# A change to a kernel

A Trainium2 kernel in Tile for eight cores. Each change is traced through the code before it is run; then its result is given, and at the end why.

## The inputs

From the reference program:

~~~python
kernel_name = 'mk_adj_resnorm_d4_adj_256_d4dc5c'
~~~

The reference program's inputs, by name, type and shape, before any split over the cores:

~~~text
x: bfloat16 [4096, 256]
adj: bfloat16 [4096, 4096]
L0_gnn_Wqkv: bfloat16 [256, 768]
L0_gnn_bqkv: bfloat16 [768]
L0_gnn_Wout: bfloat16 [256, 256]
L0_gnn_bout: bfloat16 [256]
L0_gnn_graph_bias: bfloat16 [1, 1, 1]
L1_gnn_W: bfloat16 [256, 256]
L1_gnn_a: bfloat16 [512]
L2_gnn_W: bfloat16 [256, 256]
L2_gnn_b: bfloat16 [256]
L3_gnn_W: bfloat16 [256, 256]
~~~

## The kernel

This version passes the check below.

~~~python
from concourse import bass, mybir, masks
BF = mybir.dt.bfloat16
F32 = mybir.dt.float32
I32 = mybir.dt.int32
ALU = mybir.AluOpType
ACTF = mybir.ActivationFunctionType
AX = mybir.AxisListType
EPS = 1e-5
D_LO, D_HI = 1e-25, 1e30
AB_HI = 30.0
T = 4
R = 8
KV = 516
GROUP = [list(range(R))]
def input_shard_spec():
    return {"adj": (("core_a", "core_b", "hbm"), None)}
def kernel(tc, ins, outs):
    nc = tc.nc
    pid = nc.sync.partition_id()
    pidv = nc.vector.partition_id()
    out = outs[0]
    with tc.sbuf_pool(name="keep", bufs=1) as keep, tc.sbuf_pool(name="work", bufs=2) as work:
        ET = mybir.EngineType
        early = tc.manual_schedule(engines={ET.PE, ET.Activation, ET.DVE, ET.Pool, ET.SP})
        early.__enter__()
        nc.scalar.preload_act_table_set("natural_log_exp_and_others")
        xo = keep.tile([128, T, 256], BF, name="xo")
        nc.sync.dma_start(out=xo[:], in_=ins["x"][bass.ds(pid * 512, 512), :].rearrange("(t p) d -> p t d", p=128))
        wqkv = keep.tile([128, 2, 768], BF, name="wqkv")
        bqk = keep.tile([128, 4], BF, name="bqk")
        bvr = keep.tile([1, 256], BF, name="bvr")
        gb = keep.tile([128, 1], BF, name="gb")
        ident = keep.tile([128, 128], BF, name="ident")
        qblk = keep.tile([128, 2, T, 2, 128], BF, name="qblk")
        a12 = keep.tile([128, 2, 2], BF, name="a12")
        a12s = keep.tile([128, 4], BF, name="a12s")
        bias0 = keep.tile([128, 256], BF, name="bias0")
        bias2 = keep.tile([128, 256], BF, name="bias2")
        wout = keep.tile([128, 2, 256], BF, name="wout")
        w1 = keep.tile([128, 2, 260], BF, name="w1")
        w2n = keep.tile([128, 2, 256], BF, name="w2n")
        w3 = keep.tile([128, 2, 256], BF, name="w3")
        eps = keep.tile([128, 1], F32, name="eps")
        nc.vector.memset(eps[:], EPS)
        onesc = keep.tile([128, 1], BF, name="onesc")
        nc.vector.memset(onesc[:], 1.0)
        onesr = keep.tile([1, 128], BF, name="onesr")
        nc.vector.memset(onesr[:], 1.0)
        bqkf = keep.tile([128, 4], F32, name="bqkf")
        gbf = keep.tile([128, 1], F32, name="gbf")
        adjT = [keep.tile([128, R, 512], BF, name=f"adjT{t}") for t in range(T)]
        kvs = [keep.tile([128, KV], BF, name=f"kvs{t}") for t in range(T)]
        kva = [keep.tile([128, R, KV], BF, name=f"kva{t}") for t in range(T)]
        s1 = [keep.tile([128, 259], BF, name=f"s1_{t}") for t in range(T)]
        e1 = [keep.tile([128, R, 260], BF, name=f"e1_{t}") for t in range(T)]
        s2 = [keep.tile([128, 258], BF, name=f"s2_{t}") for t in range(T)]
        s3 = [keep.tile([128, 256], BF, name=f"s3_{t}") for t in range(T)]
        s4 = [keep.tile([128, 256], BF, name=f"s4_{t}") for t in range(T)]
        cb = keep.tile([128, 512], F32, name="cb")
        eb = keep.tile([128, 512], BF, name="eb")
        xb = keep.tile([128, T, 256], F32, name="xb")
        xn = keep.tile([128, T, 256], BF, name="xn")
        x2p = keep.tile([128, T, 256], F32, name="x2p")
        deg = keep.tile([128, T], F32, name="deg")
        dinv = keep.tile([128, T], F32, name="dinv")
        dinv2 = keep.tile([128, T], F32, name="dinv2")
        av = keep.tile([128, T], F32, name="av")
        w2T = keep.tile([128, 2, 256], BF, name="w2T")
        wa1r = keep.tile([128, 2, 2, 128], BF, name="wa1r")
        bad = keep.tile([128, T], F32, name="bad")
        flag = keep.tile([1, 1], I32, name="flag")
        shared = [a[:] for g in (kva, e1) for a in g]
        adjq = ins["adj"].rearrange("(q p) c -> q p c", p=128)
        outv = out[:, :].rearrange("(r t p) f -> t p r f", r=R, p=128)
        def gather(dst, src, cc, k):
            dst = dst[:, :, 0:src.shape[-1]]
            inc = cc.remote_dma_broadcast_einops(dst, src[:], remote_sem=cc.sems[k], repeat="R p f -> S p R f")
            cc.wait_inc(cc.sems[k], inc, acquire=[dst])
        def rsqrt(o, i, bias):
            nc.scalar.activation(o, i, ACTF.Ln, bias=bias)
            nc.scalar.activation(o, o, ACTF.Exp, scale=-0.5)
        def ln_tiles():
            return work.tile([128, 6], F32, name="st"), work.tile([128, 2], F32, name="mv"), work.tile([128, 1], F32, name="rs")
        def layernorm(src_ap, dst):
            st, mv, rs = ln_tiles()
            nc.vector.bn_stats(out=st[:], in_=src_ap)
            nc.vector.bn_aggr(out=mv[:], in_=st[:])
            rsqrt(rs[:], mv[:, 1:2], eps[:])
            nc.vector.tensor_scalar(out=dst, in0=src_ap, scalar1=mv[:, 0:1], scalar2=rs[:], op0=ALU.subtract, op1=ALU.mult)
        def transposed_stages(psum, src_bf):
            tp = psum.tile([128, 2, 128], BF, name="xtp", tag="ep", bufs=1)
            for k in range(2):
                nc.tensor.transpose(tp[:, k, :], src_bf[:, k * 128:(k + 1) * 128], ident[:])
            yield
            xt = work.tile([128, 2, 128], BF, name="xt")
            nc.scalar.copy(xt[:], tp[:])
            return xt
        def transposed(psum, src_bf, tag="ep"):
            tp = psum.tile([128, 2, 128], BF, name="xtp", tag=tag, bufs=2 if tag == "tp" else 1)
            for k in range(2):
                nc.tensor.transpose(tp[:, k, :], src_bf[:, k * 128:(k + 1) * 128], ident[:])
            xt = work.tile([128, 2, 128], BF, name="xt")
            nc.scalar.copy(xt[:], tp[:])
            return xt
        def accumulators(psa):
            return [psa.tile([128, 512], F32, name="accs", tag=f"accs{q}", bufs=1) for q in range(T)]
        def l0_head(acc, t, slow):
            a4 = acc[:, 0:260].rearrange("p (h c) -> p h c", h=4)
            den = work.tile([128, 4], F32, name="den")
            nc.vector.tensor_copy(den[:], a4[:, :, 64])
            rc = work.tile([128, 4], F32, name="rc")
            nc.vector.reciprocal(rc[:], den[:])
            o = work.tile([128, 4, 64], BF, name="o")
            nc.vector.tensor_tensor(out=o[:], in0=a4[:, :, 0:64], in1=rc[:].unsqueeze(2).to_broadcast([128, 4, 64]), op=ALU.mult)
            if not slow:
                nc.vector.tensor_copy(deg[:, t:t + 1], acc[:, 260:261])
            return den, o
        def l0_epilogue(ps, den, o, t, slow, cc):
            ot = yield from transposed_stages(ps, o[:].rearrange("p h c -> p (h c)"))
            yield
            py = ps.tile([128, 256], F32, name="py", tag="ep", bufs=1)
            for k in range(2):
                nc.tensor.matmul(py[:], lhsT=ot[:, k, :], rhs=wout[:, k, :], start=(k == 0), stop=(k == 1))
            yield
            y = work.tile([128, 256], F32, name="y")
            nc.vector.tensor_tensor(out=y[:], in0=py[:], in1=xb[:, t, :], op=ALU.add)
            st, mv, rs = ln_tiles()
            nc.vector.bn_stats(out=st[:], in_=y[:])
            nc.vector.bn_aggr(out=mv[:], in_=st[:])
            yield
            yield
            rsqrt(rs[:], mv[:, 1:2], eps[:])
            yield
            nc.vector.tensor_scalar(out=xn[:, t, :], in0=y[:], scalar1=mv[:, 0:1], scalar2=rs[:], op0=ALU.subtract, op1=ALU.mult)
            yield
            x1T = yield from transposed_stages(ps, xn[:, t, :])
            yield
            pw = ps.tile([128, 258], F32, name="pw", tag="ep", bufs=1)
            for k in range(2):
                nc.tensor.matmul(pw[:], lhsT=x1T[:, k, :], rhs=w1[:, k, 0:258], start=(k == 0), stop=False, skip_group_check=True)
            for k in range(2):
                nc.tensor.matmul(pw[:, 256:258], lhsT=x1T[:, k, :], rhs=w1[:, k, 258:260], start=False, stop=(k == 1), skip_group_check=True)
            yield
            if slow:
                nc.vector.tensor_copy(av[:, t:t + 1], pw[:, 256:257])
                nc.vector.tensor_copy(s1[t][:, 0:256], pw[:, 0:256])
                nc.vector.memset(s1[t][:, 256:257], 1.0)
            else:
                B = work.tile([128, 1], F32, name="B")
                nc.scalar.activation(B[:], pw[:, 257:258], ACTF.Exp)
                nc.scalar.copy(s1[t][:, 256:257], B[:])
                nc.vector.tensor_scalar(out=s1[t][:, 0:256], in0=pw[:, 0:256], scalar1=B[:], scalar2=None, op0=ALU.mult)
            nc.vector.tensor_copy(s1[t][:, 257:258], pw[:, 257:258])
            nc.vector.tensor_tensor(out=s1[t][:, 258:259], in0=pw[:, 257:258], in1=s1[t][:, 257:258], op=ALU.subtract)
            gather(e1[t], s1[t], cc, 4 + t)
            if not slow:
                ok = work.tile([128, 6], F32, name="ok")
                nc.vector.tensor_copy(ok[:, 4:6], pw[:, 256:258])
                yield
                pb = ps.tile([128, 128], F32, name="pb", tag="ep", bufs=1)
                for k in range(2):
                    for x in range(2):
                        nc.tensor.matmul(pb[:], lhsT=wa1r[:, k, x, :], rhs=x1T[:, k, :], start=(k == 0 and x == 0), stop=(k == 1 and x == 1))
                yield
                c = slice(t * 128, (t + 1) * 128)
                nc.scalar.activation(eb[:, c], pb[:], ACTF.Exp, scale=-0.8)
                nc.vector.tensor_scalar(out=cb[:, c], in0=pb[:], scalar1=-0.8, scalar2=None, op0=ALU.mult)
                yield
                nc.gpsimd.tensor_tensor(out=ok[:, 4:6], in0=ok[:, 4:6], in1=ok[:, 4:6], op=ALU.mult)
                nc.gpsimd.tensor_scalar(out=ok[:, 4:6], in0=ok[:, 4:6], scalar1=AB_HI * AB_HI, scalar2=None, op0=ALU.is_lt)
                hi = work.tile([128, 4], F32, name="hi")
                nc.gpsimd.tensor_scalar(out=hi[:], in0=den[:], scalar1=D_HI, scalar2=None, op0=ALU.is_lt)
                nc.gpsimd.tensor_scalar(out=ok[:, 0:4], in0=den[:], scalar1=D_LO, scalar2=None, op0=ALU.is_gt)
                nc.gpsimd.tensor_tensor(out=ok[:, 0:4], in0=ok[:, 0:4], in1=hi[:], op=ALU.mult)
                nc.gpsimd.tensor_tensor(out=ok[:, 0:2], in0=ok[:, 0:2], in1=ok[:, 2:4], op=ALU.mult)
                nc.gpsimd.tensor_tensor(out=ok[:, 0:2], in0=ok[:, 0:2], in1=ok[:, 4:6], op=ALU.mult)
                nc.gpsimd.tensor_tensor(out=ok[:, 0:1], in0=ok[:, 0:1], in1=ok[:, 1:2], op=ALU.mult)
                nc.gpsimd.tensor_scalar(out=bad[:, t:t + 1], in0=ok[:, 0:1], scalar1=-1.0, scalar2=1.0, op0=ALU.mult, op1=ALU.add)
            yield
        def l1_epilogue(ps, acc, t, cc):
            rc = work.tile([128, 1], F32, name="rc1")
            nc.vector.reciprocal(rc[:], acc[:, 256:257])
            y = work.tile([128, 256], F32, name="y")
            nc.vector.scalar_tensor_tensor(out=y[:], in0=acc[:, 0:256], scalar=rc[:], in1=xn[:, t, :], op0=ALU.mult, op1=ALU.add)
            st, mv, rs = ln_tiles()
            nc.vector.bn_stats(out=st[:], in_=y[:])
            nc.vector.bn_aggr(out=mv[:], in_=st[:])
            yield
            rsqrt(rs[:], mv[:, 1:2], eps[:])
            yield
            nc.vector.tensor_scalar(out=xn[:, t, :], in0=y[:], scalar1=mv[:, 0:1], scalar2=rs[:], op0=ALU.subtract, op1=ALU.mult)
            yield
            x2T = transposed(ps, xn[:, t, :], "tp")
            yield
            pz = ps.tile([128, 256], F32, name="pz", tag=("acc", "ep")[t % 2], bufs=1)
            for k in range(2):
                nc.tensor.matmul(pz[:], lhsT=x2T[:, k, :], rhs=w2T[:, k, :], start=(k == 0), stop=(k == 1))
            yield
            nc.vector.tensor_scalar(out=s2[t][:, 0:256], in0=pz[:], scalar1=dinv2[:, t:t + 1], scalar2=None, op0=ALU.mult)
            nc.gpsimd.tensor_copy(s2[t][:, 256:258], bad[:, t:t + 1].to_broadcast([128, 2]))
            gather(kva[t], s2[t], cc, 8 + t)
            nc.gpsimd.tensor_tensor(out=x2p[:, t, :], in0=xn[:, t, :], in1=bias2[:], op=ALU.add)
            yield
        def l2_epilogue(ps, acc, t, cc):
            y = work.tile([128, 256], F32, name="y")
            nc.vector.scalar_tensor_tensor(out=y[:], in0=acc[:, 0:256], scalar=dinv2[:, t:t + 1], in1=x2p[:, t, :], op0=ALU.mult, op1=ALU.add)
            st, mv, rs = ln_tiles()
            nc.vector.bn_stats(out=st[:], in_=y[:])
            nc.vector.bn_aggr(out=mv[:], in_=st[:])
            rsqrt(rs[:], mv[:, 1:2], eps[:])
            nc.vector.tensor_scalar(out=xn[:, t, :], in0=y[:], scalar1=mv[:, 0:1], scalar2=rs[:], op0=ALU.subtract, op1=ALU.mult)
            yield
            yield
            yield
            yield
            x3T = transposed(ps, xn[:, t, :], "tp")
            yield
            yield
            pz = ps.tile([128, 256], F32, name="pz", tag=("acc", "ep")[t % 2], bufs=1)
            for k in range(2):
                nc.tensor.matmul(pz[:], lhsT=x3T[:, k, :], rhs=w3[:, k, :], start=(k == 0), stop=(k == 1))
            nc.vector.tensor_scalar(out=s3[t][:], in0=pz[:], scalar1=dinv[:, t:t + 1], scalar2=None, op0=ALU.mult)
            gather(e1[t], s3[t], cc, 12 + t)
            yield
        def l3_epilogue(ps, acc, t, cc):
            hr = work.tile([128, 256], F32, name="hr")
            nc.scalar.activation(hr[:], acc[:, 0:256], ACTF.Relu, scale=dinv[:, t:t + 1])
            y = work.tile([128, 256], F32, name="y")
            nc.vector.tensor_tensor(out=y[:], in0=hr[:], in1=xn[:, t, :], op=ALU.add)
            layernorm(y[:], s4[t][:])
            gather(kva[t], s4[t], cc, 16 + t)
            nc.sync.dma_start(out=outv[t], in_=kva[t][:, :, 0:256])
            yield
        def propagate(ps, psa, src, epilogue, cc, active, advance, middle=None):
            acc = accumulators(psa)
            def part(t, q, last=False):
                for r in range(R):
                    nc.tensor.matmul(acc[q][:, 0:256], lhsT=adjT[t][:, r, q * 128:(q + 1) * 128], rhs=src[t][:, r, 0:256], start=(t == 0 and r == 0), stop=(t == T - 1 and r == R - 1))
                    if r % 4 == 3:
                        advance()
            for t, q in ((0, 0), (0, 1), (1, 0), (1, 1), (0, 2), (0, 3)):
                part(t, q)
            if middle:
                middle()
            for q in range(T):
                if q >= 2:
                    part(1, q)
                for t in range(2, T):
                    part(t, q)
                active.append(epilogue(ps, acc[q], q, cc))
        def sum_flags(ps):
            pfl = ps.tile([1, R], F32, name="pfl", tag="ep", bufs=1)
            for t in range(T):
                nc.tensor.matmul(pfl[:], lhsT=onesc[:], rhs=kva[t][:, :, 256], start=(t == 0), stop=(t == T - 1))
            fl = work.tile([1, 1], F32, name="fl")
            nc.vector.tensor_reduce(out=fl[:], in_=pfl[:], op=ALU.add, axis=AX.X)
            nc.vector.tensor_copy(flag[:], fl[:])
        def tail_layers(ps, psa, cc, active, advance, middle=None):
            propagate(ps, psa, kva, l2_epilogue, cc, active, advance)
            propagate(ps, psa, e1, l3_epilogue, cc, active, advance, middle)
            while active:
                advance()
        def slow_path():
            with (tc.psum_pool(name="ps", bufs=2) as ps, tc.psum_pool(name="psa", bufs=1) as psa,
                  tc.sbuf_pool(name="slow", bufs=1) as sl,
                  tc.collective(replica_groups=GROUP, shared_outs=shared, sems=20) as cc):
                na = sl.tile([128, R, T, 128], BF, name="na")
                mk = sl.tile([128, R, T, 128], BF, name="mk")
                s = sl.tile([128, T, R, 128], F32, name="s")
                p = sl.tile([128, T, R, 128], BF, name="p")
                ones = sl.tile([128, 128], BF, name="ones")
                nc.vector.memset(ones[:], 1.0)
                def chunks():
                    for t in range(T):
                        for g in (0, 4):
                            yield t, g, s[:, t, g:g + 4, :], na[:, g:g + 4, t, :], mk[:, g:g + 4, t, :]
                def masked(sc, mc, big):
                    pen = sl.tile([128, 4, 128], F32, name="pen", bufs=2)
                    nc.vector.tensor_scalar(out=pen[:], in0=mc, scalar1=big, scalar2=-big, op0=ALU.mult, op1=ALU.add)
                    nc.vector.tensor_tensor(out=sc, in0=sc, in1=mc, op=ALU.mult)
                    nc.vector.tensor_tensor(out=sc, in0=sc, in1=pen[:], op=ALU.add)
                def softmax_sum(acc_ap, rhs):
                    m = sl.tile([128, 1], F32, name="m")
                    flat = s[:].rearrange("p t r c -> p (t r c)")
                    nc.vector.tensor_reduce(out=m[:], in_=flat, op=ALU.max, axis=AX.X)
                    nm = sl.tile([128, 1], F32, name="nm")
                    nc.vector.tensor_scalar(out=nm[:], in0=m[:], scalar1=-1.0, scalar2=None, op0=ALU.mult)
                    for t in range(T):
                        nc.scalar.activation(p[:, t], s[:, t], ACTF.Exp, bias=nm[:])
                    for t in range(T):
                        tp = ps.tile([128, R, 128], BF, name="ptp", tag="tp")
                        for r in range(R):
                            nc.tensor.transpose(tp[:, r, :], p[:, t, r, :], ident[:])
                        pT = sl.tile([128, R, 128], BF, name="pT", bufs=2)
                        nc.vector.tensor_copy(pT[:], tp[:])
                        for r in range(R):
                            nc.tensor.matmul(acc_ap, lhsT=pT[:, r, :], rhs=rhs(t, r), start=(t == 0 and r == 0), stop=(t == T - 1 and r == R - 1), skip_group_check=True)
                def drain(gen):
                    for _ in gen:
                        pass
                for t in range(T):
                    gather(kva[t], kvs[t], cc, t)
                for q in range(T):
                    nc.sync.dma_start(out=na[:].rearrange("p r t c -> p (r t c)"), in_=adjq[q])
                    nc.vector.tensor_scalar(out=mk[:], in0=na[:], scalar1=0.0, scalar2=None, op0=ALU.not_equal)
                    o4 = sl.tile([128, 260], F32, name="o4")
                    for hd in range(4):
                        pr, hh = hd // 2, hd % 2
                        for t, g, sc, nac, mc in chunks():
                            S = psa.tile([128, 4, 128], F32, name="Sq", tag="accs0")
                            for r in range(4):
                                nc.tensor.matmul(S[:, r, :], lhsT=qblk[:, pr, q, hh, :], rhs=kva[t][:, g + r, pr * 128:(pr + 1) * 128], start=True, stop=True, skip_group_check=True)
                            gba = sl.tile([128, 4, 128], F32, name="gba", bufs=2)
                            nc.vector.tensor_scalar(out=gba[:], in0=nac, scalar1=gbf[:], scalar2=None, op0=ALU.mult)
                            nc.vector.scalar_tensor_tensor(out=sc, in0=S[:], scalar=0.125, in1=gba[:], op0=ALU.mult, op1=ALU.add)
                            masked(sc, mc, 1e9)
                        acc = psa.tile([128, 512], F32, name="acch", tag="accs1")
                        softmax_sum(acc[:, 0:65], lambda t, r: kva[t][:, r, 256 + hd * 65:256 + (hd + 1) * 65])
                        nc.vector.tensor_copy(o4[:, hd * 65:(hd + 1) * 65], acc[:, 0:65])
                    den, o = l0_head(o4, q, True)
                    drain(l0_epilogue(ps, den, o, q, True, cc))
                bf = sl.tile([128, T, R, 2], F32, name="bf")
                for t in range(T):
                    nc.vector.tensor_copy(bf[:, t], e1[t][:, :, 257:259])
                for q in range(T):
                    nc.sync.dma_start(out=na[:].rearrange("p r t c -> p (r t c)"), in_=adjq[q])
                    nc.vector.tensor_scalar(out=mk[:], in0=na[:], scalar1=0.0, scalar2=None, op0=ALU.is_gt)
                    own = mk[:, bass.ds(pidv, 1), q, :]
                    nc.vector.tensor_tensor(out=own, in0=own, in1=ident[:].unsqueeze(1), op=ALU.max)
                    for t, g, sc, nac, mc in chunks():
                        S = psa.tile([128, 4, 128], F32, name="bq", tag="accs0")
                        for r in range(4):
                            for x in range(2):
                                dg = sl.tile([128, 128], BF, name="dg", bufs=2)
                                nc.vector.tensor_scalar(out=dg[:], in0=ident[:], scalar1=bf[:, t, g + r, x:x + 1], scalar2=None, op0=ALU.mult)
                                nc.tensor.matmul(S[:, r, :], lhsT=ones[:], rhs=dg[:], start=(x == 0), stop=(x == 1), skip_group_check=True)
                        z = sl.tile([128, 4, 128], F32, name="z", bufs=2)
                        nc.vector.tensor_scalar(out=z[:], in0=S[:], scalar1=av[:, q:q + 1], scalar2=None, op0=ALU.add)
                        nc.vector.scalar_tensor_tensor(out=sc, in0=z[:], scalar=0.2, in1=z[:], op0=ALU.mult, op1=ALU.max)
                        masked(sc, mc, 9e15)
                    acc = psa.tile([128, 512], F32, name="acch", tag="accs1")
                    softmax_sum(acc[:, 0:257], lambda t, r: e1[t][:, r, 0:257])
                    h1 = sl.tile([128, 257], F32, name="h1", tag=f"h1_{q}")
                    nc.vector.tensor_copy(h1[:], acc[:, 0:257])
                    drain(l1_epilogue(ps, h1, q, cc))
                active = []
                def advance():
                    for a in list(active):
                        drain(a)
                        active.remove(a)
                tail_layers(ps, psa, cc, active, advance)
        with tc.psum_pool(name="ps", bufs=2) as ps, tc.collective(replica_groups=GROUP, shared_outs=shared, sems=20) as cc:
            psa_open = tc.psum_pool(name="psa", bufs=1, reuse_waits="tile")
            with tc.sbuf_pool(name="m0p", bufs=1) as m0p:
                m0 = [m0p.tile([128, R, 512], BF, name=f"m0_{t}") for t in range(T)]
                fac = {}
                def factors(t):
                    bb = work.tile([128, R], F32, name="bb", tag=f"bb{t}", bufs=1)
                    nc.vector.tensor_tensor(out=bb[:], in0=e1[t][:, :, 257], in1=e1[t][:, :, 258], op=ALU.add)
                    Ff = work.tile([128, R], F32, name="Ff", tag=f"Ff{t}", bufs=1)
                    nc.scalar.activation(Ff[:], bb[:], ACTF.Exp, scale=-0.8)
                    lf = work.tile([128, R], F32, name="lf", tag=f"lf{t}", bufs=1)
                    nc.vector.tensor_scalar(out=lf[:], in0=bb[:], scalar1=-0.8, scalar2=None, op0=ALU.mult)
                    fac[t] = (Ff, lf)
                with tc.sbuf_pool(name="l0", bufs=1) as l0, tc.psum_pool(name="pss", bufs=2) as pss:
                    anat = [l0.tile([128, R, T, 128], BF, name="anat", tag="anat", bufs=2) for q in range(T)]
                    def load_adj(eng, q):
                        eng.dma_start(out=anat[q][:].rearrange("p r t c -> p (r t c)"), in_=adjq[q])
                    nc.scalar.dma_start(out=wqkv[:], in_=ins["L0_gnn_Wqkv"].rearrange("(k p) n -> p k n", p=128))
                    with nc.allow_non_contiguous_dma(reason="small vectors"):
                        nc.scalar.dma_start(out=bqk[:], in_=ins["L0_gnn_bqkv"][0:512].rearrange("(c p) -> p c", p=128))
                        nc.scalar.dma_start(out=bvr[:], in_=ins["L0_gnn_bqkv"][512:768].rearrange("(o n) -> o n", o=1))
                        nc.scalar.dma_start(out=gb[:], in_=ins["L0_gnn_graph_bias"].rearrange("a b c -> a (b c)").to_broadcast([128, 1]))
                    load_adj(nc.sync, 0)
                    masks.make_identity(nc, ident[:])
                    nc.gpsimd.memset(qblk[:], 0.0)
                    for t in range(T):
                        nc.vector.memset(kvs[t][:, 256:516].rearrange("p (h c) -> p h c", h=4)[:, :, 64:65], 1.0)
                    xoT = l0.tile([128, 2, 512], BF, name="xoT")
                    for k in range(2):
                        tp = ps.tile([128, 512], BF, name="tp0", tag="tp")
                        for t in range(T):
                            nc.tensor.transpose(tp[:, t * 128:(t + 1) * 128], xo[:, t, k * 128:(k + 1) * 128], ident[:])
                        (nc.vector.tensor_copy if k == 0 else nc.scalar.copy)(xoT[:, k, :], tp[:])
                    nc.vector.tensor_copy(bqkf[:], bqk[:])
                    nc.vector.tensor_copy(gbf[:], gb[:])
                    steps = [(q, t) for q in range(T) for t in range(T)]
                    items = [(q, t, r) for (q, t) in steps for r in range(0, R, 2)]
                    tps, ees, nzs, mms, Ss, pes, pms, accs = {}, {}, {}, {}, {}, {}, {}, {}
                    def b_transpose(n):
                        if n < len(steps):
                            q, t = steps[n]
                            tps[n] = ps.tile([128, R, 128], BF, name="tpa", tag="tp")
                            for r in range(R):
                                nc.tensor.transpose(tps[n][:, r, :], anat[q][:, r, t, :], ident[:])
                    def b_copy(n):
                        if n < len(steps):
                            q, t = steps[n]
                            nc.vector.tensor_copy(adjT[t][:, :, q * 128:(q + 1) * 128], tps[n][:])
                    def b_exp(n):
                        if n < len(steps):
                            ees[n] = l0.tile([128, R, 128], BF, name="ee", bufs=2)
                            nc.scalar.activation(ees[n][:], tps[n][:], ACTF.Exp, scale=gbf[:])
                    def b_nonzero(n):
                        if n < len(steps):
                            q, t = steps[n]
                            nzs[n] = l0.tile([128, R, 128], BF, name="nz", bufs=2)
                            nc.vector.tensor_scalar(out=nzs[n][:], in0=adjT[t][:, :, q * 128:(q + 1) * 128], scalar1=0.0, scalar2=None, op0=ALU.not_equal)
                    def b_mask(n):
                        if n < len(steps):
                            mms[n] = l0.tile([128, R, 128], BF, name="mm", bufs=2)
                            nc.vector.tensor_tensor(out=mms[n][:], in0=ees.pop(n)[:], in1=nzs.pop(n)[:], op=ALU.mult)
                    def b_mask1(n):
                        q, t = steps[n]
                        qc = slice(q * 128, (q + 1) * 128)
                        nc.gpsimd.tensor_scalar(out=m0[t][:, :, qc], in0=adjT[t][:, :, qc], scalar1=0.0, scalar2=None, op0=ALU.is_gt)
                    def own_mask1(n):
                        q, t = steps[n]
                        if t == q:
                            own = m0[t][:, bass.ds(pidv, 1), q * 128:(q + 1) * 128]
                            nc.vector.tensor_tensor(out=own, in0=own, in1=ident[:].unsqueeze(1), op=ALU.max)
                    def scores(n):
                        if n < len(items):
                            q, t, r = items[n]
                            Ss[n] = pss.tile([128, 2, 4, 128], F32, name="S", tag="S", bufs=2)
                            for i in range(2):
                                for pr in range(2):
                                    nc.tensor.matmul(Ss[n][:, i, 2 * pr:2 * pr + 2, :], lhsT=kva[t][:, r + i, pr * 128:(pr + 1) * 128], rhs=qblk[:, pr, q, :, :], start=True, stop=True, skip_group_check=True)
                    def expo(n):
                        pes[n] = l0.tile([128, 2, 4, 128], BF, name="pe", bufs=3)
                        nc.scalar.activation(pes[n][:], Ss.pop(n)[:], ACTF.Exp, scale=0.125)
                    def mask(n):
                        q, t, r = items[n]
                        pms[n] = l0.tile([128, 2, 4, 128], BF, name="pm", bufs=4)
                        nc.vector.tensor_tensor(out=pms[n][:], in0=pes.pop(n)[:], in1=mms[n // 4][:, r:r + 2, :].unsqueeze(2).to_broadcast([128, 2, 4, 128]), op=ALU.mult)
                    def values(n):
                        q, t, r = items[n]
                        if t == 0 and r == 0:
                            accs[q] = ps.tile([128, 261], F32, name="acc", tag="acc", bufs=1)
                        acc, pm = accs[q], pms.pop(n)
                        for i in range(2):
                            first, last = (t == 0 and r + i == 0), (t == T - 1 and r + i == R - 1)
                            for hd in range(4):
                                nc.tensor.matmul(acc[:, hd * 65:(hd + 1) * 65], lhsT=pm[:, i, hd, :], rhs=kva[t][:, r + i, 256 + hd * 65:256 + (hd + 1) * 65], start=(first and hd == 0), stop=last, skip_group_check=True)
                            nc.tensor.matmul(acc[:, 260:261], lhsT=adjT[t][:, r + i, q * 128:(q + 1) * 128], rhs=onesc[:], start=False, stop=last, skip_group_check=True)
                    pk0 = pss.tile([128, 2, 128], F32, name="pk0", tag="S", bufs=2)
                    pkr = pss.tile([128, 2, 512], F32, name="pkr", tag="S", bufs=2)
                    def keys(dst, c0, c1):
                        for pr in range(2):
                            for k in range(2):
                                nc.tensor.matmul(dst[:, pr, 0:c1 - c0], lhsT=wqkv[:, k, 256 + pr * 128:256 + (pr + 1) * 128], rhs=xoT[:, k, c0:c1], start=(k == 0), stop=(k == 1), skip_group_check=True)
                    def own_kv(t):
                        src = pk0[:] if t == 0 else pkr[:, :, (t - 1) * 128:t * 128]
                        for pr in range(2):
                            nc.vector.tensor_scalar(out=kvs[t][:, pr * 128:(pr + 1) * 128], in0=src[:, pr, :], scalar1=bqkf[:, 2 + pr:3 + pr], scalar2=None, op0=ALU.add)
                        pv = ps.tile([128, 256], F32, name="pv", tag="ep", bufs=1)
                        for k in range(2):
                            nc.tensor.matmul(pv[:], lhsT=xoT[:, k, t * 128:(t + 1) * 128], rhs=wqkv[:, k, 512:768], start=(k == 0), stop=False)
                        nc.tensor.matmul(pv[:], lhsT=onesr[:], rhs=bvr[:], start=False, stop=True)
                        v4 = kvs[t][:, 256:516].rearrange("p (h c) -> p h c", h=4)
                        nc.scalar.copy(v4[:, :, 0:64], pv[:].rearrange("p (h c) -> p h c", h=4))
                        gather(kva[t], kvs[t], cc, t)
                    def own_q(pr):
                        pq = ps.tile([128, T, 128], F32, name="pq", tag="acc", bufs=1)
                        for k in range(2):
                            nc.tensor.matmul(pq[:], lhsT=wqkv[:, k, pr * 128:(pr + 1) * 128], rhs=xoT[:, k, :], start=(k == 0), stop=(k == 1))
                        for hh in range(2):
                            pp = slice(hh * 64, hh * 64 + 64)
                            if hh == 0:
                                nc.vector.tensor_scalar(out=qblk[pp, pr, :, hh, :], in0=pq[pp, :, :], scalar1=bqkf[pp, pr:pr + 1], scalar2=None, op0=ALU.add)
                            else:
                                nc.scalar.activation(qblk[pp, pr, :, hh, :], pq[pp, :, :], ACTF.Identity, bias=bqkf[pp, pr:pr + 1])
                    keys(pk0, 0, 128)
                    own_kv(0)
                    own_q(0)
                    own_q(1)
                    keys(pkr, 128, 512)
                    b_transpose(0)
                    b_copy(0)
                    own_kv(1)
                    b_exp(0)
                    b_nonzero(0)
                    scores(0)
                    b_mask(0)
                    own_kv(2)
                    own_kv(3)
                    b_transpose(1)
                    load_adj(nc.gpsimd, 1)
                    with nc.allow_non_contiguous_dma(reason="small vectors"):
                        nc.gpsimd.dma_start(out=a12s[:], in_=ins["L1_gnn_a"].rearrange("(c p) -> p c", p=128))
                        nc.gpsimd.dma_start(out=bias0[:], in_=ins["L0_gnn_bout"].rearrange("(o n) -> o n", o=1).to_broadcast([128, 256]))
                        nc.gpsimd.dma_start(out=bias2[:], in_=ins["L2_gnn_b"].rearrange("(o n) -> o n", o=1).to_broadcast([128, 256]))
                    nc.gpsimd.dma_start(out=wout[:], in_=ins["L0_gnn_Wout"].rearrange("(k p) n -> p k n", p=128))
                    nc.gpsimd.dma_start(out=w1[:, :, 0:256], in_=ins["L1_gnn_W"].rearrange("(k p) n -> p k n", p=128))
                    nc.gpsimd.dma_start(out=w2n[:], in_=ins["L2_gnn_W"].rearrange("(k p) n -> p k n", p=128))
                    nc.gpsimd.dma_start(out=w3[:], in_=ins["L3_gnn_W"].rearrange("(k p) n -> p k n", p=128))
                    def later_weights():
                        for t in range(T):
                            nc.gpsimd.tensor_tensor(out=xb[:, t, :], in0=xo[:, t, :], in1=bias0[:], op=ALU.add)
                        nc.vector.tensor_copy(a12[:], a12s[:].rearrange("p (s k) -> p k s", s=2))
                        w1T = l0.tile([128, 2, 256], BF, name="w1T")
                        for (src, dst) in ((w1, w1T), (w2n, w2T)):
                            tp = ps.tile([128, 2, 256], BF, name="tpw", tag="ep", bufs=1)
                            for a in range(2):
                                for b in range(2):
                                    nc.tensor.transpose(tp[:, b, a * 128:(a + 1) * 128], src[:, a, b * 128:(b + 1) * 128], ident[:])
                            nc.vector.tensor_copy(dst[:], tp[:])
                            yield
                        for k in range(2):
                            pa = ps.tile([128, 2], F32, name="pa", tag="ep", bufs=1)
                            for c in range(2):
                                nc.tensor.matmul(pa[:], lhsT=w1T[:, c, k * 128:(k + 1) * 128], rhs=a12[:, c, :], start=(c == 0), stop=(c == 1))
                            nc.vector.tensor_copy(w1[:, k, 256:258], pa[:])
                            nc.vector.tensor_tensor(out=w1[:, k, 258:260], in0=pa[:], in1=w1[:, k, 256:258], op=ALU.subtract)
                            for x in range(2):
                                nc.vector.tensor_copy(wa1r[:, k, x, :], w1[:, k, 256 + 2 * x:257 + 2 * x].to_broadcast([128, 128]))
                            yield
                    load_adj(nc.sync, 2)
                    load_adj(nc.sync, 3)
                    extra = None
                    def finish_values(m):
                        values(m)
                        q = items[m][0]
                        if m % 16 == 15:
                            return l0_epilogue(ps, *l0_head(accs[q], q, False), q, False, cc)
                    for n, (q, t, r) in enumerate(items):
                        st, i = n // 4, n % 4
                        scores(n + 1)
                        expo(n)
                        fresh = finish_values(n - 2) if n > 1 else None
                        if i == 0:
                            b_copy(st + 1)
                            if st > 0:
                                own_mask1(st - 1)
                        mask(n)
                        if i == 1:
                            b_transpose(st + 2)
                            b_nonzero(st + 1)
                        elif i == 2:
                            b_exp(st + 1)
                        elif i == 3:
                            b_mask(st + 1)
                            b_mask1(st)
                        if n == 56:
                            factors(0)
                            factors(1)
                        if n == 8:
                            fresh = later_weights()
                        if fresh:
                            extra = fresh
                        elif extra:
                            next(extra, None)
                    finish_values(len(items) - 2)
                    own_mask1(len(steps) - 1)
                    last = finish_values(len(items) - 1)
                def degree_scales():
                    rsqrt(dinv[:], deg[:], 0.0)
                    yield
                    zz = work.tile([128, T], F32, name="zz")
                    nc.vector.tensor_scalar(out=zz[:], in0=deg[:], scalar1=0.0, scalar2=None, op0=ALU.is_equal)
                    dd = work.tile([128, T], F32, name="dd")
                    nc.vector.tensor_tensor(out=dd[:], in0=deg[:], in1=zz[:], op=ALU.add)
                    yield
                    rsqrt(dd[:], dd[:], 0.0)
                    yield
                    yield
                    nc.vector.tensor_scalar(out=zz[:], in0=zz[:], scalar1=-1.0, scalar2=1.0, op0=ALU.mult, op1=ALU.add)
                    nc.vector.tensor_tensor(out=dinv2[:], in0=dd[:], in1=zz[:], op=ALU.mult)
                with tc.sbuf_pool(name="l1", bufs=1, reuse_waits="tile") as l1:
                    psa = psa_open.__enter__()
                    acc = accumulators(psa)
                    def prepare(task):
                        t, r, q0, q1 = task
                        if t not in fac:
                            factors(t)
                        c, n = slice(q0 * 128, q1 * 128), (q1 - q0) * 128
                        pf = l1.tile([128, 2, n], BF, name="pf", tag="pf", bufs=5)
                        for i in range(2):
                            if (r + i) % 3 == 1:
                                rl = l1.tile([128, n], F32, name="rl", tag="rl", bufs=2)
                                nc.scalar.activation(rl[:], cb[:, c], ACTF.Relu, bias=fac[t][1][:, r + i:r + i + 1])
                                nc.scalar.activation(pf[:, i, :], rl[:], ACTF.Exp)
                            elif r + i == 6:
                                nc.gpsimd.tensor_scalar(out=pf[:, i, :], in0=eb[:, c], scalar1=fac[t][0][:, r + i:r + i + 1], scalar2=1.0, op0=ALU.mult, op1=ALU.max)
                        return pf
                    def products(t, r2, q0, q1, pm):
                        for r in (r2, r2 + 1):
                            for q in range(q0, q1):
                                nc.tensor.matmul(acc[q][:, 0:257], lhsT=pm[:, r - r2, (q - q0) * 128:(q - q0 + 1) * 128], rhs=e1[t][:, r, 0:257], start=(t == 0 and r == 0), stop=(t == T - 1 and r == R - 1))
                    active = [last]
                    def staged(gen, delay):
                        for _ in range(delay):
                            yield
                        yield from gen
                    def advance():
                        for g in list(active):
                            try:
                                next(g)
                            except StopIteration:
                                active.remove(g)
                    pairs = range(0, R, 2)
                    tasks = [(0, r, 0, 3) for r in pairs] + [(1, r, 0, 3) for r in (0, 2)]
                    late = len(tasks)
                    tasks += [(0, r, 3, 4) for r in pairs] + [(1, r, 3, 4) for r in (0, 2)] + [(1, r, 0, 4) for r in (4, 6)]
                    tasks += [(t, r, 0, 2) for t in (2, 3) for r in pairs]
                    half = len(tasks)
                    tasks += [(t, r, 2, 4) for t in (2, 3) for r in pairs]
                    pfs, masked = {}, []
                    def apply_mask(t, r, q0, q1, pf):
                        c = slice(q0 * 128, q1 * 128)
                        pm = l1.tile([128, 2, (q1 - q0) * 128], BF, name="pm1", tag="pm1", bufs=4)
                        nc.vector.tensor_tensor(out=pm[:], in0=pf[:], in1=m0[t][:, r:r + 2, c], op=ALU.mult)
                        return t, r, q0, q1, pm
                    for k, task in enumerate(tasks):
                        if k == late:
                            while active:
                                advance()
                            active.append(degree_scales())
                        for a in range(k, min(k + 3, len(tasks) if k >= late else late)):
                            if a not in pfs:
                                pfs[a] = prepare(tasks[a])
                        t, r, q0, q1 = task
                        c, n, pf = slice(q0 * 128, q1 * 128), (q1 - q0) * 128, pfs.pop(k)
                        pfs[k] = None
                        for i in range(2):
                            if (r + i) % 3 != 1 and r + i != 6:
                                nc.vector.tensor_scalar(out=pf[:, i, :], in0=eb[:, c], scalar1=fac[t][0][:, r + i:r + i + 1], scalar2=1.0, op0=ALU.mult, op1=ALU.max)
                                advance()
                        if k:
                            masked.append(apply_mask(*unmasked))
                            advance()
                        if len(masked) > 1:
                            products(*masked.pop(0))
                        unmasked = (t, r, q0, q1, pf)
                        if k == half + 1:
                            active += [staged(l1_epilogue(ps, acc[0], 0, cc), 2), staged(l1_epilogue(ps, acc[1], 1, cc), 4)]
                    masked.append(apply_mask(*unmasked))
                    while masked:
                        products(*masked.pop(0))
                    active += [l1_epilogue(ps, acc[2], 2, cc), l1_epilogue(ps, acc[3], 3, cc)]
            tail_layers(ps, psa, cc, active, advance, lambda: sum_flags(ps))
            psa_open.__exit__(None, None, None)
            early.__exit__(None, None, None)
        need = nc.values_load(flag[0:1, 0:1], min_val=0, max_val=4096)
        with tc.If(need > 0):
            slow_path()
~~~

## The check

Each version is built for the chip and then run in the instruction-level simulator with its race detector on. The run must end, and the outputs must be finite and agree with the reference within bounds. A version can fail by a data race, a semaphore race, a deadlock, NaN or inf, wrong values, a read of memory that it has not written, or a refusal by the build. The simulator fills memory that was never written with NaN and refuses most reads of bytes that still belong to an earlier tile. Tile gives a tile its slot at its first write; tiles of one tag take their slots in the order in which the code first writes them, while other ready work may be reordered; a deadlock over slots is found when the kernel is built.

## Change 1, to the kernel above

~~~diff
--- before.py
+++ after.py
@@ -49,7 +49,8 @@
         bqkf = keep.tile([128, 4], F32, name="bqkf")
         gbf = keep.tile([128, 1], F32, name="gbf")
         adjT = [keep.tile([128, R, 512], BF, name=f"adjT{t}") for t in range(T)]
-        kvs = [keep.tile([128, KV], BF, name=f"kvs{t}") for t in range(T)]
+        kvs_all = keep.tile([128, T, KV], BF, name="kvs")
+        kvs = [kvs_all[:, t, :] for t in range(T)]
         kva = [keep.tile([128, R, KV], BF, name=f"kva{t}") for t in range(T)]
         s1 = [keep.tile([128, 259], BF, name=f"s1_{t}") for t in range(T)]
         e1 = [keep.tile([128, R, 260], BF, name=f"e1_{t}") for t in range(T)]
@@ -373,9 +374,8 @@
                         nc.scalar.dma_start(out=gb[:], in_=ins["L0_gnn_graph_bias"].rearrange("a b c -> a (b c)").to_broadcast([128, 1]))
                     load_adj(nc.sync, 0)
                     masks.make_identity(nc, ident[:])
-                    nc.gpsimd.memset(qblk[:], 0.0)
-                    for t in range(T):
-                        nc.vector.memset(kvs[t][:, 256:516].rearrange("p (h c) -> p h c", h=4)[:, :, 64:65], 1.0)
+                    nc.vector.memset(qblk[:], 0.0)
+                    nc.vector.memset(kvs_all[:, :, 256:516].rearrange("p t (h c) -> p t h c", h=4)[:, :, :, 64:65], 1.0)
                     xoT = l0.tile([128, 2, 512], BF, name="xoT")
                     for k in range(2):
                         tp = ps.tile([128, 512], BF, name="tp0", tag="tp")
@@ -449,41 +449,46 @@
                         for pr in range(2):
                             for k in range(2):
                                 nc.tensor.matmul(dst[:, pr, 0:c1 - c0], lhsT=wqkv[:, k, 256 + pr * 128:256 + (pr + 1) * 128], rhs=xoT[:, k, c0:c1], start=(k == 0), stop=(k == 1), skip_group_check=True)
-                    def own_kv(t):
-                        src = pk0[:] if t == 0 else pkr[:, :, (t - 1) * 128:t * 128]
+                    def key_bias(src, t0, t1):
                         for pr in range(2):
-                            nc.vector.tensor_scalar(out=kvs[t][:, pr * 128:(pr + 1) * 128], in0=src[:, pr, :], scalar1=bqkf[:, 2 + pr:3 + pr], scalar2=None, op0=ALU.add)
-                        pv = ps.tile([128, 256], F32, name="pv", tag="ep", bufs=1)
+                            nc.vector.tensor_scalar(out=kvs_all[:, t0:t1, pr * 128:(pr + 1) * 128], in0=src[:, pr, 0:(t1 - t0) * 128].rearrange("p (t c) -> p t c", t=t1 - t0), scalar1=bqkf[:, 2 + pr:3 + pr], scalar2=None, op0=ALU.add)
+                    def own_v(t, tag):
+                        pv = ps.tile([128, 256], F32, name="pv", tag=tag, bufs=1)
                         for k in range(2):
                             nc.tensor.matmul(pv[:], lhsT=xoT[:, k, t * 128:(t + 1) * 128], rhs=wqkv[:, k, 512:768], start=(k == 0), stop=False)
                         nc.tensor.matmul(pv[:], lhsT=onesr[:], rhs=bvr[:], start=False, stop=True)
                         v4 = kvs[t][:, 256:516].rearrange("p (h c) -> p h c", h=4)
                         nc.scalar.copy(v4[:, :, 0:64], pv[:].rearrange("p (h c) -> p h c", h=4))
-                        gather(kva[t], kvs[t], cc, t)
-                    def own_q(pr):
-                        pq = ps.tile([128, T, 128], F32, name="pq", tag="acc", bufs=1)
-                        for k in range(2):
-                            nc.tensor.matmul(pq[:], lhsT=wqkv[:, k, pr * 128:(pr + 1) * 128], rhs=xoT[:, k, :], start=(k == 0), stop=(k == 1))
-                        for hh in range(2):
-                            pp = slice(hh * 64, hh * 64 + 64)
-                            if hh == 0:
-                                nc.vector.tensor_scalar(out=qblk[pp, pr, :, hh, :], in0=pq[pp, :, :], scalar1=bqkf[pp, pr:pr + 1], scalar2=None, op0=ALU.add)
-                            else:
-                                nc.scalar.activation(qblk[pp, pr, :, hh, :], pq[pp, :, :], ACTF.Identity, bias=bqkf[pp, pr:pr + 1])
+                    def own_q(q0, q1):
+                        n = (q1 - q0) * 128
+                        for pr in range(2):
+                            pq = ps.tile([128, q1 - q0, 128], F32, name="pq", tag="acc" if q0 + pr == 0 else "ep", bufs=1)
+                            for k in range(2):
+                                nc.tensor.matmul(pq[:], lhsT=wqkv[:, k, pr * 128:(pr + 1) * 128], rhs=xoT[:, k, q0 * 128:q1 * 128], start=(k == 0), stop=(k == 1))
+                            for hh in range(2):
+                                pp = slice(hh * 64, hh * 64 + 64)
+                                if pr == 0:
+                                    nc.vector.tensor_scalar(out=qblk[pp, pr, q0:q1, hh, :], in0=pq[pp, :, :], scalar1=bqkf[pp, pr:pr + 1], scalar2=None, op0=ALU.add)
+                                else:
+                                    nc.scalar.activation(qblk[pp, pr, q0:q1, hh, :], pq[pp, :, :], ACTF.Identity, bias=bqkf[pp, pr:pr + 1])
+                            yield
                     keys(pk0, 0, 128)
-                    own_kv(0)
-                    own_q(0)
-                    own_q(1)
+                    key_bias(pk0, 0, 1)
+                    own_v(0, "ep")
+                    gather(kva[0], kvs[0], cc, 0)
+                    for _ in own_q(0, 1):
+                        pass
                     keys(pkr, 128, 512)
                     b_transpose(0)
+                    key_bias(pkr, 1, 4)
                     b_copy(0)
-                    own_kv(1)
                     b_exp(0)
                     b_nonzero(0)
+                    for t in range(1, T):
+                        own_v(t, ("acc", "ep")[t % 2])
+                        gather(kva[t], kvs[t], cc, t)
+                    b_mask(0)
                     scores(0)
-                    b_mask(0)
-                    own_kv(2)
-                    own_kv(3)
                     b_transpose(1)
                     load_adj(nc.gpsimd, 1)
                     with nc.allow_non_contiguous_dma(reason="small vectors"):
@@ -546,6 +551,8 @@
                             factors(1)
                         if n == 8:
                             fresh = later_weights()
+                        if n == 5:
+                            fresh = own_q(1, T)
                         if fresh:
                             extra = fresh
                         elif extra:
~~~

### Trace

1. The diff, hunk by hunk.
 - Hunk 1: four `kvs{t}` tiles become one `kvs_all` [128, 4, 516] BF; `kvs[t]` is now a slice of it.
 - Hunk 2: the `qblk` memset moves from GpSimd to Vector; four ones memsets become one over `kvs_all`.
 - Hunk 3a: `own_kv` splits into `key_bias` (pk0, pkr, tag S), `own_v` (tag acc or ep) and an explicit `gather`.
 - Hunk 3b: `own_q(q0, q1)` becomes a generator over query tiles, with `pq` in acc or ep.
 - Hunk 3c: the prologue is reordered. Gathers 1 to 3 come before `scores(0)`, and `key_bias(pkr, 1, 4)` before `b_copy(0)`.
 - Hunk 4: at n == 5, `fresh = own_q(1, T)`.

2. Hunk 1: does each use of `kvs[t]` still work on a slice? `gather` takes `src.shape[-1]` = 516 and `src[:]`, both defined on an access pattern of shape [128, 516]. Its dim 0 steps one row of `kvs_all` (2064 elements), and the free run of 516 is contiguous. The Trainium skill's SBUF page takes partitions from dim 0, stepping exactly one row, which this does. `kvs[t][:, 256:516].rearrange(...)` has the same form as `acc[:, 0:260].rearrange(...)`. The data is 4 × 1032 = 4128 bytes as before. The slow path only reads `kvs[t]`, under the same name.

3. Hunk 1: does sharing a tile let a gather's DMA read meet a Vector write? Gather 0 reads elements 0 to 515. `key_bias(pkr, 1, 4)` writes 516t + pr·128 with t = 1..3, that is 516..643, 1032..1159 and 1548..1675 for pr = 0, and the next 128 of each for pr = 1. None lies below 516. Gather 1 reads 516..1031 while `own_v(2)` writes from 1032 + 256. All disjoint, so at worst a conservative dependency adds a wait on an earlier instruction.

4. Hunk 2: are all ones columns and zeros there before they are read? The 4-D view has t stride 516 and h stride 65, column 64: in each t, elements 256 + 65h + 64 = 320, 385, 450, 515. `own_v` fills `v4[:, :, 0:64]`, the other 64 of each 65. With `key_bias` on 0..255, every one of the 516 elements is written before its gather. The view has three free dims, the last of size 1.

5. Hunk 2, `qblk`: Vector now zeroes 2048 BF per partition. `nc.vector.tensor_scalar(out=qblk[pp, pr, q0:q1, hh, :]` follows on the same engine with a tracked write-after-write; the ScalarE writes for pr = 1 depend on the memset across engines. Tile creates both waits from recorded accesses. Half-blocks not written (hh = 0 on partitions 64–127, hh = 1 on 0–63) keep the zeros. Is a GpSimd wait lost? `make_identity` is separate and retains its own dependencies.

6. Hunk 3a, `key_bias` shapes. With pk0: `src[:, pr, 0:128]` becomes [128, 1, 128], output `kvs_all[:, 0:1, ...]` the same. With pkr: `0:384` becomes [128, 3, 128], output [128, 3, 128]. `keys(pkr, 128, 512)` writes exactly `dst[:, pr, 0:384]`; column j·128 is token tile 1 + j, matching t0 = 1. The bias column 2 + pr is unchanged. Output is BF in SBUF and input PSUM F32, legal for Vector.

7. Tag S: can the two slots lock up? The order of first writes is pk0, pkr, S[0], S[1]. S[0] needs pk0 released, whose last reader is `key_bias(pk0, 0, 1)`, earlier in the code. S[1] is written at n = 0 and needs pkr released, whose last reader is `key_bias(pkr, 1, 4)`, before `b_copy(0)`. Each wait points backward. Accumulation bits in pk0: both pr share a bank, but pr = 0 ends before pr = 1 starts, so the new `start` clears only finished bits.

8. Tags acc and ep, one slot each, in order.
 - Prologue: `own_v(0)` ep; `own_q(0,1)`: pr = 0 has q0 + pr = 0, so acc; pr = 1 is ep. Then `own_v(1)` ep, `own_v(2)` acc, `own_v(3)` ep.
 - Loop: `accs[0]` acc at n = 2; `own_q(1, T)` has q0 = 1, so both pr are ep; `later_weights` ep from n = 9.
 
 Could `pq` at q0 = 1 fall into acc while `accs[0]` is live? 1 + 0 and 1 + 1 are both nonzero, so no. Every previous holder's reader (a Vector or ScalarE copy) is earlier in code. A `pq` of [128, 3, 128] F32 is 1536 bytes, one bank. Total banks: tp 2, acc 1, ep 1, S 2 × 2, making 8.

9. Hunk 3b, `own_q` data: for q0 = 0, `pq` [128, 1, 128] comes from `xoT[:, k, 0:128]`; for (1, 4), [128, 3, 128] from `xoT[:, k, 128:512]`. Output slices `qblk[pp, pr, q0:q1, hh, :]` have shape [64, 1, 128] or [64, 3, 128], equal to `pq[pp, :, :]`. Each `pq` is read by one engine only, Vector for pr = 0 and ScalarE for pr = 1, so its two readers do not meet in a bank.

10. Hunk 4: does the generator finish before it is replaced? At n = 5, `finish_values(3)` returns None, then `fresh = own_q(1, T)` and `extra = fresh`, without a `next`. At n = 6 `finish_values(4)` gives None, so `next` runs all of pr = 0 to its yield. At n = 7 it runs all of pr = 1. At n = 8 `later_weights` replaces `extra`; the dropped generator had only its end left. Exactly enough trips.

11. Who reads q ≥ 1 first? Items have 16 per q, so `scores(16)` is issued at n = 15, after n = 7. At n = 6 and 7 the scores still read `qblk[:, pr, 0, :, :]`, offsets 0..255 of each pr block; the writes begin at 256. No overlap. The slow path also finds all of `qblk` filled.

12. Hunk 3c: does moving `scores(0)` after gathers 1–3 create a cycle across cores? Those gathers depend on `xoT`, `wqkv` and local pv copies, not on `scores(0)`, so each core sends them without needing gather 0. Semaphore indices remain t = 0..3, one gather each. `b_mask(0)` consumes `ees[0]` and `nzs[0]`, both created before it. `b_transpose(1)` takes the second tp slot; `b_transpose(2)` follows the readers of the first. The loop variable `t` is rebound only at kernel level; the new helpers take arguments.

13. Weighing: no step yielded a fault. The riskiest new access is the deferred `qblk` fill, closed by `next` at n = 6 and 7 before `scores(16)` at n = 15, with `q0 + pr == 0` keeping it out of the live acc bank. The remaining doubt is how the remote broadcast treats a slice of a larger tile. The forecast is a pass.

Verdict before the run: it passes the check (chance of passing: 87 in 100).

### Result

The version passed the check.

## Why change 1 passed

A near version deadlocked:

~~~text
concourse.bass_interp.DeadlockException: Deadlock detected!
Tile anat_195 (needed by I-313, InstDMACopy from kernel.py::369) is waiting for a slot of tag 'anat' (without tag= or offset=, a tile's tag is its name) of pool 'l0' (bufs=2); all of that tag's slots are held by anat_193, anat_194.
Tile pq_460 (needed by I-461, InstMatmult from kernel.py::467) is waiting for a slot of tag 'acc' of pool 'ps' (bufs=1); all of that tag's slots are held by acc_351.
If the tiles on a line above must be live at the same time, raise bufs= for their tag or give some of them another tag.
[cut]
~~~

From that version to this one:

~~~diff
--- before.py
+++ after.py
@@ -463,5 +463,5 @@
                         n = (q1 - q0) * 128
                         for pr in range(2):
-                            pq = ps.tile([128, q1 - q0, 128], F32, name="pq", tag=("acc", "ep")[pr], bufs=1)
+                            pq = ps.tile([128, q1 - q0, 128], F32, name="pq", tag="acc" if q0 + pr == 0 else "ep", bufs=1)
                             for k in range(2):
                                 nc.tensor.matmul(pq[:], lhsT=wqkv[:, k, pr * 128:(pr + 1) * 128], rhs=xoT[:, k, q0 * 128:q1 * 128], start=(k == 0), stop=(k == 1))
~~~

The easiest place to break is the query work deferred into the layer-0 loop. `accs[0]` takes the only `acc` slot when `values(0)` runs at n = 2. It keeps it until `l0_head` reads it after `values(15)`, at n = 17. The generator set by `fresh = own_q(1, T)` at n = 5 writes its first `pq` at n = 6, inside that span.

The line `tag="acc" if q0 + pr == 0 else "ep"` keeps `acc` for the prologue's first `pq`, whose readers are finished before n = 2. For q0 = 1 both `pq` tiles use `ep`.

In the near version `("acc", "ep")[pr]` sends pr = 0 to `acc`. The message says so: `pq_460`, needed by the matmul I-461, waits for `acc`, held by `acc_351`. The later `values` matmuls that would finish `acc_351` stand behind I-461 on the tensor engine, whose order `tc.manual_schedule` likely keeps as written. The rule comes from the message: a one-slot tag cannot serve two tiles live at once.

The message also lists `anat_195`. Its part in the cycle is not pinned: `b_transpose(3)`, the last reader of `anat[0]`, comes at n = 5, before I-461, and the message is cut.

The trace in hindsight. Step 8 decided it: with q0 = 1, "1 + 0 and 1 + 1 are both nonzero, so no" `pq` enters `acc` while `accs[0]` is live, and the near version's message confirms that this was the danger. Steps 10 and 11 add that the generator does its last work at n = 7, before `scores(16)` at n = 15; both counts hold on a recount. The pass settles, for the simulator, step 13's doubt about broadcasting a slice of `kvs_all`; a chip run is not run.

To carry over. When work is deferred into a loop as a generator, check for each PSUM tile it writes whether the one-slot tag is held, at that trip, by an accumulator whose last reader comes later in the code.
